# A change to a kernel

A Trainium2 kernel in raw Bass. Each change is traced through the code before it is run; then its result is given, and at the end why.

## The inputs

The reference program's inputs, by name, type and shape:

~~~text
L0_attn_hidden_states: float32 [1, 1024, 512]
L0_attn_Wq_a: float32 [512, 192]
L0_attn_q_a_ln_w: float32 [192]
L0_attn_Wq_b: float32 [192, 6144]
L0_attn_Wkv_a: float32 [512, 128]
L0_attn_kv_a_ln_w: float32 [64]
L0_attn_Wkv_b: float32 [64, 8192]
L0_attn_Wo: float32 [4096, 512]
L0_ffn_weight: float32 [512, 512]
L0_ffn_bias: float32 [512]
L0_ffn_lora_A: float32 [3, 16, 512]
L0_ffn_lora_B: float32 [3, 512, 16]
L0_ffn_lora_start_indices: int32 [4]
L1_attn_wq: float32 [512, 512]
L1_attn_bq: float32 [512]
L1_attn_wk: float32 [512, 128]
L1_attn_bk: float32 [128]
L1_attn_wv: float32 [512, 128]
L1_attn_bv: float32 [128]
L1_ffn_weight: float32 [512, 512]
L2_attn_w_q: float32 [512, 512]
L2_attn_w_k: float32 [512, 512]
L2_attn_w_v: float32 [512, 512]
L2_attn_w_o: float32 [512, 512]
L2_ffn_gate_w: float32 [1376, 512]
L2_ffn_up_w: float32 [1376, 512]
L2_ffn_down_w: float32 [512, 1376]
L2_ffn_gate_scale: float32 []
L2_ffn_up_scale: float32 []
L2_ffn_down_scale: float32 []
L3_attn_w_down: float32 [128, 512]
L3_attn_b_down: float32 [128]
L3_attn_w_up: float32 [512, 128]
L3_attn_b_up: float32 [512]
L3_attn_gate1: float32 []
L3_attn_hy_in_w: float32 [552, 128]
L3_attn_hy_conv_w: float32 [288, 1, 7]
L3_attn_hy_conv_b: float32 [288]
L3_attn_hy_dt_bias: float32 [4]
L3_attn_hy_A_log: float32 [4]
L3_attn_hy_D: float32 [4]
L3_attn_hy_fcD_w: float32 [4, 256]
L3_attn_hy_norm_w: float32 [256]
L3_attn_hy_out_w: float32 [128, 256]
L3_ffn_gate_w: float32 [8, 512]
L3_ffn_base_w: float32 [512, 512]
L3_ffn_base_b: float32 [512]
L3_ffn_lora_A: float32 [8, 16, 512]
L3_ffn_lora_B: float32 [8, 512, 16]
~~~

## The kernel

This version passes the check below. Parts that the changes do not touch are left out, as marked.

~~~python
from contextlib import ExitStack
import numpy as np
import concourse.bass as bass
from concourse import mybir
P = 128
T = 1024
NT = T // P
D = 512
KC = D // P
LN_EPS = 1e-5
ALU = mybir.AluOpType
ACT = mybir.ActivationFunctionType
AX = mybir.AxisListType
# ... lines 14 to 19 left out
class Chip:
# ... lines 21 to 26 left out
        self.ident = self.sb("ident", [P, P])
# ... lines 28 to 34 left out
        self.ps = ctx.enter_context(nc.psum_tensor("ps", [P, 8, 512], F32))
        self.count = {}
        self.sems = {}
    def sb(self, name, shape, dt=F32):
        return self.ctx.enter_context(self.nc.sbuf_tensor(name, shape, dt))
# ... lines 40 to 57 left out
    s_load, _ = chip.shared("x_moved", 48)
# ... lines 59 to 70 left out
class Norms:
    GPSIMD_SUMS = (0, 1)
    def __init__(self, chip, residual, last, f_rows=None):
        self.chip, self.residual, self.last = chip, residual, last
# ... lines 75 to 82 left out
        chip.spent(ln_stats=4 * N, ln_prepared=2 * N, ln_pow=N, ln_applied=N, ln_scaled=2 * N,
                   ln_added=len(self.GPSIMD_SUMS) * residual,
                   ln_summed=(NT // 2 - len(self.GPSIMD_SUMS)) * residual)
# ... lines 86 to 90 left out
    def vector(self, dve, k):
        chip, nc = self.chip, self.chip.nc
        s_stats, s_prepared, s_scaled, s_summed = (
            chip.sem("ln_" + n) for n in ("stats", "prepared", "scaled", "summed"))
        if self.residual and k >= 2 and k - 2 not in self.GPSIMD_SUMS:
            pair = slice(2 * (k - 2), 2 * (k - 2) + 2)
# ... lines 97 to 99 left out
        for n, p in self.steps[k]:
# ... lines 101 to 105 left out
            done = self.count("stats", (n, p), 4)
# ... lines 107 to 112 left out
            pair = slice(2 * p, 2 * p + 2)
# ... lines 114 to 117 left out
    def gpsimd(self, pool):
        chip, nc = self.chip, self.chip.nc
        s_prepared, s_pow, s_applied, s_scaled, s_added = (
            chip.sem("ln_" + n) for n in ("prepared", "pow", "applied", "scaled", "added"))
        def add(p):
            pool.wait_ge(s_scaled, self.count("scaled", (0, p), 2))
            pair = slice(2 * p, 2 * p + 2)
            nc.gpsimd.tensor_tensor(chip.x[:, pair, :], chip.x[:, pair, :], chip.f[:, pair, :],
                                    ALU.add).then_inc(s_added, 1)
        for k, step in enumerate(self.steps):
            for n, p in step:
                pair = slice(2 * p, 2 * p + 2)
# ... lines 130 to 138 left out
        chip, nc = self.chip, self.chip.nc
# ... lines 140 to 151 left out
        chip = self.chip
# ... lines 153 to 159 left out
    chip.normed = True
    f_rows = chip.sem("f_rows")
    norms = Norms(chip, True, chip.last, (f_rows, chip.base("f_rows")))
    chip.spent(f_rows=NT)
    return f_rows, norms
def renorm(chip, name, add_f, loads=None):
    nc, ps, f = chip.nc, chip.ps, chip.f
    norms = None if chip.normed else Norms(chip, bool(add_f), False)
    chip.normed = False
# ... lines 169 to 203 left out
    chip.spent(ln_turned=NT)
# ... lines 205 to 222 left out
def l0_ffn(chip, add_f, W, bias, A, B, starts, want):
    nc, ps, yT = chip.nc, chip.ps, chip.yT
# ... lines 225 to 227 left out
    s_m, s_low, s_lowT = (chip.sem("l0f_" + n) for n in ("mask", "low", "lowT"))
    with ExitStack() as mem:
# ... lines 230 to 237 left out
        lowT = mem.enter_context(nc.sbuf_tensor("l0f_lowT", [NA * R, T], F32))
# ... lines 239 to 294 left out
    nc, ps, yT = chip.nc, chip.ps, chip.yT
# ... lines 296 to 365 left out
    nc, ps, yT = chip.nc, chip.ps, chip.yT
# ... lines 367 to 454 left out
def l3_attn(chip, add_f, WD, bd, WU, bu, gate, IN, conv_w, conv_b, Dh, FCD, norm_w, OUT):
    nc, ps, yT = chip.nc, chip.ps, chip.yT
    DIN, NH = 2 * P, 4
    s_pr, s_e = (chip.sem("l3a_" + n) for n in ("prepared", "gate_exp"))
    s_pe, s_act, s_dve, s_pool = (chip.sem("l3a_" + n) for n in ("pe_done", "act_done", "dve_done", "pool_done"))
    with ExitStack() as mem:
        def sb(name, shape, dt=F32):
            return mem.enter_context(nc.sbuf_tensor("l3a_" + name, shape, dt))
# ... lines 463 to 476 left out
        ones = sb("ones", [P, 2])
# ... lines 478 to 539 left out
        chip.spent(l3a_pe_done=2)
# ... lines 541 to 657 left out
def l3_ffn(chip, add_f, GT, W, bias, A, B, iota):
    nc, ps, yT = chip.nc, chip.ps, chip.yT
    E, R = 8, 16
    s_w, b_w = chip.shared("weights_loaded", 16 * 6)
    s_low, s_r, s_e, s_lw, s_t, s_lT = (
        chip.sem("l3f_" + n) for n in ("low", "route", "exp", "weighted", "turned", "lowT"))
    with ExitStack() as mem:
        def sb(name, shape, dt=F32):
            return mem.enter_context(nc.sbuf_tensor("l3f_" + name, shape, dt))
# ... lines 667 to 692 left out
        with nc.Block() as block:
            @block.tensor
            def _(pe):
# ... lines 696 to 707 left out
                for t in range(NT):
                    if t == 0:
                        pe.wait_ge(s_lT, 2)
                    bank = (6, 7, 0, 1, 2, 3, 4, 5)[t]
# ... lines 712 to 773 left out
GROUP = 4
GROUPS = HEADS // GROUP
HALVES = 2
SPAN = T // HALVES
UNITS = GROUPS * HALVES
QT = NT // HALVES
STEPS = NT * 2
PAIRS_OF_MAX = 2 * QT * 2
SLOTS = 3
RING = 2
ST_BANKS = 3
MAX_ROW = 3 * HD
EXT = MAX_ROW + 1
AHEAD = 8
# ... lines 788 to 790 left out
def rows_out(chip, name, W):
    nc, ps, f, yT = chip.nc, chip.ps, chip.f, chip.yT
    s_w, b_w = chip.shared("weights_loaded", 16)
    s_row, b_row = chip.shared("rows", NT)
    s_t, s_c = (chip.sem(name + n) for n in ("_out_turned", "_out_copied"))
# ... lines 796 to 835 left out
def split_qk(chip, name, mem, a, kv_heads, rope, add_f, q_dram, k_dram, wv, bv, vext):
    nc, ps, yT = chip.nc, chip.ps, chip.yT
    NV = kv_heads * HD
    def sb(n, shape, dt=F32):
        return mem.enter_context(nc.sbuf_tensor(f"{name}_{n}", shape, dt))
# ... lines 841 to 866 left out
    tiles = [(u, i) for u, unit in enumerate(units) for i in range(len(unit[2]))]
    s_mm, b_mm = chip.shared("sa_qk", len(tiles))
    s_high, b_high = chip.shared("sa_qk_high", len(tiles))
    s_low, b_low = chip.shared("sa_qk_low", len(tiles))
# ... lines 871 to 883 left out
    renorm(chip, name, add_f, loads=loads)
# ... lines 885 to 891 left out
    with nc.Block() as block:
        @block.tensor
        def _(pe):
            pe.wait_ge(s_w, b_w + 16 * NL)
            for u, (w, _, cols, _, M, _) in enumerate(units):
                for i, col in enumerate(cols):
                    bank = (4 * (u % 2) + 2 * i) if rope else 2 * (u % 2)
# ... lines 899 to 909 left out
        def _(act):
            n = 0
            for u, (_, b, cols, bc, M, _) in enumerate(units):
                if rope:
                    for i in range(2):
# ... lines 915 to 918 left out
                        bank = 4 * (u % 2) + 2 * i
# ... lines 920 to 973 left out
    nc, ps, f = chip.nc, chip.ps, chip.f
# ... lines 975 to 985 left out
def attend(chip, name, mem, kv_heads, q_dram, k_dram, wv, bv, vext):
    nc, ps, f = chip.nc, chip.ps, chip.f
# ... lines 988 to 990 left out
    def sb(n, shape, dt=F32):
        return mem.enter_context(nc.sbuf_tensor(f"{name}_{n}", shape, dt))
# ... lines 993 to 995 left out
    prob = sb("prob", [P, 4, GROUP, SPAN])
    osb = sb("osb", [P, SPAN])
    mx = sb("mx", [P, 2, 2, 2, QT, 2])
    mcol = sb("mcol", [P, 4 * QT])
    mrow = sb("mrow", [4 * QT, P], F32R)
# ... lines 1001 to 1007 left out
    s_mm, b_mm = chip.shared("sa_max_scores", UNITS * PAIRS_OF_MAX)
    s_red, b_red = chip.shared("sa_reduced", UNITS * PAIRS_OF_MAX)
    s_neg, b_neg = chip.shared("sa_negated", UNITS)
    s_mt, b_mt = chip.shared("sa_max_turned", UNITS)
    s_mrow, b_mrow = chip.shared("sa_max_rows", UNITS)
    s_st, b_st = chip.shared("sa_scores", UNITS * STEPS)
    s_exp, b_exp = chip.shared("sa_exps", 2 * UNITS * STEPS)
# ... lines 1015 to 1044 left out
    def banks(job):
        first = ST_BANKS + 2 * (ring_of[job] % RING)
# ... lines 1047 to 1060 left out
    def place(m):
        u, i = divmod(m, PAIRS_OF_MAX)
        p, rest = divmod(i, QT * 2)
# ... lines 1064 to 1077 left out
    with nc.Block() as block:
        @block.sync
        def _(sp):
            def load(g):
                s, slot = loaded[g % SLOTS][0], g % SLOTS
                for hf in range(2):
                    heads = slice(g * GROUP + hf, (g + 1) * GROUP, 2)
                    sp.dma_start(q_bits[64 * hf:64 * hf + 2 * HD, slot, :, :], q_dram[:, heads, :]).then_inc(s, 16)
                    sp.dma_start(q_bits[64 * hf + 2 * HD:64 * hf + 3 * HD, slot, :, :], q_dram[0:HD, heads, :]).then_inc(s, 16)
                    if not OWN_KEYS:
                        heads = slice(g, g + 1)
# ... lines 1089 to 1113 left out
        def _(pe):
            def max_pair(m):
                u, p, t, c = place(m)
                g, half = divmod(u, HALVES)
                slot, qt = g % SLOTS, half * QT + t
# ... lines 1119 to 1124 left out
                    mm = nc.tensor.matmul(banks(("pair", m))[:, hf, :], q[rows, slot, p, qt * P:(qt + 1) * P],
                                          k[rows, slot, p % KP, 512 * c:512 * c + 512], start=True, stop=True)
# ... lines 1127 to 1138 left out
            def scores(at):
# ... lines 1140 to 1150 left out
            def pv(u, j, c):
# ... lines 1152 to 1193 left out
        def _(act):
            def max_out(u):
# ... lines 1196 to 1199 left out
                nc.scalar.copy(mrow[:], banks(("turn", u))[0:4 * QT, 0, 0:P]).then_inc(s_mrow, 1)
            def o_out(n):
                act.wait_ge(s_pv, b_pv + NT * (n + 1))
                nc.scalar.copy(osb[:], O).then_inc(s_oev, 1)
            if bv is None:
                for t in range(NT):
                    act.wait_ge(s_v, b_v + t + 1)
                    nc.scalar.copy(vext[:, t, :, 0:HD], v_rows(t)).then_inc(s_vout, 1)
            max_out(0)
            for at in range(TOTAL):
                u, j, p = step_of(at)
                act.wait_ge(s_st, b_st + at + 1)
# ... lines 1212 to 1214 left out
                for hf in range(2):
                    nc.scalar.activation(prob[:, j % 4, 2 * p + hf, :], st(at, hf), ACT.Exp,
                                         scale=SCALE).then_inc(s_exp, 1)
# ... lines 1218 to 1224 left out
        def _(dve):
            def v_out(t):
                dve.wait_ge(s_v, b_v + t + 1)
                nc.vector.tensor_tensor(vext[:, t, :, 0:HD], v_rows(t), bv[:].rearrange("p (h e) -> p h e", e=HD),
                                        ALU.add).then_inc(s_vout, 1)
            def reduce_pair(m):
                u, p, t, c = place(m)
                dve.wait_ge(s_mm, b_mm + m + 1)
                nc.vector.tensor_reduce(mx[:, u % 2, :, p, t, c], banks(("pair", m)), AX.X, ALU.max).then_inc(s_red, 1)
                if (m + 1) % PAIRS_OF_MAX == 0:
                    dve.wait_ge(s_red, b_red + m + 1)
                    nc.vector.tensor_reduce(mcol[:], mx[:, u % 2].rearrange("p a b t c -> p (a b t) c"), AX.X, ALU.max,
                                            negate=True).then_inc(s_neg, 1)
            def finish(n):
                g, half = divmod(n, HALVES)
                dve.wait_ge(s_ot, b_ot + n + 1)
                both = banks(("out", n))[:, 0, :].rearrange("p (t h e) -> p t h e", h=GROUP, e=2 * HD)
                nc.vector.reciprocal(rden[:, n % 2], both[:, :, :, HD]).then_inc(s_rd, 1)
                dve.wait_ge(s_rd, b_rd + n + 1)
                rows = f[:, half * QT:(half + 1) * QT, g * GROUP * HD:(g + 1) * GROUP * HD]
                nc.vector.tensor_tensor(rows.rearrange("p t (h e) -> p t h e", e=HD), both[:, :, :, 0:HD],
                                        rden[:, n % 2].unsqueeze(3).broadcast_to([P, QT, GROUP, HD]),
                                        ALU.mult).then_inc(s_out, 1)
            for m in max_at[-1]:
                reduce_pair(m)
                if bv is not None and m % 2 == 0 and 0 < m <= PAIRS_OF_MAX:
                    v_out(m // 2 - 1)
            for at in range(TOTAL):
# ... lines 1253 to 1255 left out
                if n is not None:
                    finish(n)
            finish(UNITS - 1)
# ... lines 1259 to 1263 left out
MAX_CHUNKS = []
for _qt in range(NT):
    if _qt < 4:
        MAX_CHUNKS.append((_qt, 0, P * (_qt + 1), P * _qt))
    else:
        MAX_CHUNKS.append((_qt, 0, 512, None))
        MAX_CHUNKS.append((_qt, 1, P * (_qt - 3), P * (_qt - 4)))
NMAX = len(MAX_CHUNKS)
def l0_attn(chip, add_f, a):
    nc, ps = chip.nc, chip.ps
# ... lines 1274 to 1276 left out
    with ExitStack() as mem:
        k_high = mem.enter_context(nc.sbuf_tensor("l0a_k_high", [P, T], F32R))
        k_low = mem.enter_context(nc.sbuf_tensor("l0a_k_low", [P, T], F32R))
# ... lines 1280 to 1284 left out
        with ExitStack() as both:
# ... lines 1286 to 1288 left out
            with ExitStack() as parts:
                pe_high, pe_low, pe_rest = (
                    parts.enter_context(nc.sbuf_tensor("l0a_" + n, [P, MLA_HEADS * ROPE], F32R))
                    for n in ("pe_high", "pe_low", "pe_rest"))
                with ExitStack() as temp:
                    latents(chip, temp, add_f, a, qT0, qT1, kT, k_high, k_low, cext, pe_high, pe_low, pe_rest)
                with ExitStack() as temp:
                    mla_queries(chip, temp, a, qT0, qT1, pe_high, pe_low, pe_rest, q_dram, wo, q32, s_q, h, cext)
            with ExitStack() as temp:
                mla_heads(chip, temp, h, k_high, k_low, q_dram, q32, s_q, o_dram, s_in, s_stored)
# ... lines 1299 to 1303 left out
        s_high, s_low, s_used = (chip.sem("l0a_" + n) for n in ("high_parts", "low_parts", "pair_used"))
        s_row, b_row = chip.shared("rows", NT)
        s_f, norms = stage_norms(chip)
        with nc.Block() as block:
            @block.sync
            def _(sp):
                for i in range(3, PAIRS):
                    sp.wait_ge(s_low, 2 * (i - 3) + 1)
# ... lines 1312 to 1316 left out
            def _(pe):
                def product(t, i, last):
                    rows = slice(t * P, (t + 1) * P)
                    for k, (oo, ww) in enumerate(((o_high, w_high), (o_low, w_high), (o_high, w_low))):
                        mm = nc.tensor.matmul(ps[:, t, :], oo[:, i % 2, rows], ww[:, i % 2, :],
                                              start=i == 0 and k == 0, stop=last and k == 2)
                    return mm
                for i in range(PAIRS - 2):
                    pe.wait_ge(s_low, 2 * i + 2)
# ... lines 1326 to 1328 left out
                pe.wait_ge(s_low, 2 * PAIRS)
# ... lines 1330 to 1333 left out
            def _(act):
                for i in range(PAIRS):
# ... lines 1336 to 1338 left out
                    nc.scalar.copy(o_high[:, i % 2, :], o[:, i % 3, :]).then_inc(s_high, 1)
                    nc.scalar.copy(w_high[:, i % 2, :], wo[:, i, :]).then_inc(s_high, 1)
# ... lines 1341 to 1345 left out
            def _(dve):
                for i in range(PAIRS):
                    dve.wait_ge(s_high, 2 * i + 1)
                    nc.vector.tensor_tensor(o_low[:, i % 2, :], o[:, i % 3, :], o_high[:, i % 2, :],
                                            ALU.subtract).then_inc(s_low, 1)
                    dve.wait_ge(s_high, 2 * i + 2)
                    nc.vector.tensor_tensor(w_low[:, i % 2, :], wo[:, i, :], w_high[:, i % 2, :],
                                            ALU.subtract).then_inc(s_low, 1)
# ... lines 1354 to 1360 left out
def latents(chip, mem, add_f, a, qT0, qT1, kT, k_high, k_low, cext, pe_high, pe_low, pe_rest):
    nc, ps, yT = chip.nc, chip.ps, chip.yT
    NW = Q_RANK + KV_RANK + ROPE
    def sb(n, shape, dt=F32):
        return mem.enter_context(nc.sbuf_tensor("l0a_" + n, shape, dt))
# ... lines 1366 to 1377 left out
    s_mm, s_sq, s_ms, s_rs, s_qn, s_kf, s_rt, s_z, s_t, s_c = (
# ... lines 1379 to 1393 left out
    with nc.Block() as block:
        @block.tensor
        def _(pe):
            pe.wait_ge(s_w, b_w + 80)
            for t in range(NT):
# ... lines 1399 to 1401 left out
                mm.then_inc(s_mm, 1)
# ... lines 1403 to 1405 left out
            for b in range(3):
                for t in range(NT):
                    src = kf[:, t, :] if b == 2 else qn[:, t, b * P:(b + 1) * P]
                    mm = nc.tensor.transpose(ps[:, 2 * b + t // 4, (t % 4) * P:(t % 4 + 1) * P], src, chip.ident[:])
                mm.then_inc(s_t, 1)
        @block.scalar
        def _(act):
            act.wait_ge(s_pe_in, 32)
            nc.scalar.copy(pe_high[:], pe0[:]).then_inc(s_pe_high, 1)
            nc.scalar.copy(pe_rest[0:64, :], pe1[:]).then_inc(s_pe_high, 1)
            for t in range(NT):
                act.wait_ge(s_mm, t + 1)
# ... lines 1418 to 1433 left out
            nc.scalar.copy(k_high[:], kT).then_inc(s_c, 1)
# ... lines 1435 to 1442 left out
        def _(dve):
# ... lines 1444 to 1448 left out
            dve.wait_ge(s_mm, NT)
# ... lines 1450 to 1452 left out
            for k, (x, y) in enumerate(((ra, cos), (rb, sin), (ra, sin), (rb, cos))):
                nc.vector.tensor_tensor(tmp[:, k], x, y[:], ALU.mult).then_inc(s_rt, 1)
            dve.wait_ge(s_rt, 4)
            nc.vector.tensor_tensor(kf[:, :, KV_RANK:KV_RANK + HALF], tmp[:, 0], tmp[:, 1], ALU.subtract).then_inc(s_kf, 1)
            nc.vector.tensor_tensor(kf[:, :, KV_RANK + HALF:P], tmp[:, 2], tmp[:, 3], ALU.add).then_inc(s_kf, 1)
            for k, n in enumerate((Q_RANK, KV_RANK)):
                nc.vector.tensor_scalar(ms[:, k, :], ss[:, k, :], 1.0 / n, RMS_EPS, ALU.mult, ALU.add).then_inc(s_ms, 1)
            dve.wait_ge(s_rs, 1)
            for t in range(NT):
                dve.wait_ge(s_qn, t + 1)
                nc.vector.scalar_tensor_tensor(out=kf[:, t, 0:KV_RANK], in0=ps[:, t, Q_RANK:Q_RANK + KV_RANK],
                                               scalar=rs[:, 1, t:t + 1], in1=wkv[:], op0=ALU.mult,
                                               op1=ALU.mult).then_inc(s_kf, 1)
# ... lines 1466 to 1470 left out
            dve.wait_ge(s_c, 1)
            nc.vector.tensor_tensor(k_low[:], kT, k_high[:], ALU.subtract)
class HeadTiles:
    CV = KV_RANK + 2
    def __init__(self, nc, mem):
# ... lines 1476 to 1486 stand in the diff
    def sb(n, shape, dt=F32):
        return mem.enter_context(nc.sbuf_tensor("l0q_" + n, shape, dt))
    SLOTS = 3
    spare = chip.f[:].rearrange("p t d -> p (t d)")
    cos, sin = spare[:, 2 * T:3 * T], sb("sin", [P, T])
# ... lines 1492 to 1499 left out
    s_st = [chip.sem(f"l0q_stored{i}") for i in range(2)]
    s_c, s_hq = chip.sem("l0q_tables"), chip.sem("l0q_heads_high")
# ... lines 1502 to 1514 left out
    with nc.Block() as block:
        @block.sync
        def _(sp):
# ... lines 1518 to 1525 left out
            def store(p):
                two = q_dram[2 * p:2 * p + 2]
                sp.wait_ge(s_act, 6 * p + 8)
                for i in range(2):
                    sp.dma_start(two[i, 0:KV_RANK, :], q_lat[64 * i:64 * i + 64, p % 2, :]).then_inc(s_st[p % 2], 16)
                sp.wait_ge(s_pool, 2 * p + 2)
                for i in range(2):
                    sp.dma_start(two[i, KV_RANK:P, :], q_pe[64 * i:64 * i + 64, p % 2, :]).then_inc(s_st[p % 2], 16)
            load(0)
            for i in range(2):
                sp.dma_start(cos[64 * i:64 * i + 64, :], a["l0a_cosT"]).then_inc(s_c, 16)
                sp.dma_start(sin[64 * i:64 * i + 64, :], a["l0a_sinT"]).then_inc(s_c, 16)
# ... lines 1538 to 1544 stand in the diff
                    sp.wait_ge(s_st[0], 64)
                    for i in range(2):
                        sp.dma_start(q32[:, i, :], q_dram[i]).then_inc(s_q[i], 16)
                if p + SLOTS < PAIRS:
                    sp.wait_ge(s_pe, vo_at(p))
                    load(p + SLOTS)
            for i in range(2):
                sp.wait_ge(s_st[i], 64 * (PAIRS // 2))
        @block.tensor
        def _(pe):
# ... lines 1555 to 1562 left out
            def project(banks, high, low, rest):
                for c in range(2):
# ... lines 1565 to 1568 left out
                    nc.tensor.matmul(banks[:, c, :], rest, n_high[:, 1, cut], start=False, stop=False)
                    mm = nc.tensor.matmul(banks[:, c, :], rest, n_low[:, 1, cut], start=False, stop=True)
# ... lines 1571 to 1574 left out
            for p in range(PAIRS):
                s = p % SLOTS
                pair = slice(P * p, P * p + P)
# ... lines 1578 to 1580 left out
                project(pe_banks(p), pe_high[:, pair], pe_low[:, pair], pe_rest[:, pair]).then_inc(s_pe, 1)
# ... lines 1582 to 1593 left out
        def _(act):
            def absorbed(p):
                act.wait_ge(s_pe, absorbed_at(p))
                nc.scalar.copy(ab_high[:], AB[:, 0:P]).then_inc(s_act, 1)
                nc.scalar.copy(ab_rest[0:64, :], AB[0:64, P:2 * P]).then_inc(s_act, 1)
            nc.scalar.copy(n_high[:, 0, :], qT0).then_inc(s_act, 1)
            for i in range(2):
                nc.scalar.copy(n_high[64 * i:64 * i + 64, 1, :], qT1[0:64, :]).then_inc(s_act, 1)
            absorbed(0)
            for p in range(PAIRS):
# ... lines 1604 to 1607 left out
                for i in range(2):
                    nc.scalar.copy(turned[32 * i:32 * i + 32, p % 2, :], raw[32 - 32 * i:64 - 32 * i, :]).then_inc(s_act, 1)
                act.wait_ge(s_pe, 4 * p + 3)
                if p >= 2:
                    act.wait_ge(s_st[p % 2], 64 * (p // 2))
                nc.scalar.copy(q_lat[:, p % 2, :], wide(LAT)).then_inc(s_act, 1)
# ... lines 1614 to 1616 left out
                nc.scalar.copy(wo[:, p, :], VO).then_inc(s_act, 1)
                if p in (LATE, LATE + 1):
                    i = p - LATE
                    act.wait_ge(s_q[i], 16)
                    nc.scalar.copy(heads.q_high[:, i, :], q32[:, i, :]).then_inc(s_hq, 1)
                if p == LATE + 2:
# ... lines 1623 to 1633 stand in the diff
                nc.gpsimd.tensor_tensor(turned[0:64, b, :], turned[0:64, b, :], sin[0:64, :], ALU.mult).then_inc(s_pool, 1)
                pool.wait_ge(s_pool, 2 * p + 1)
                pool.wait_ge(s_dve, 5 * p + 8)
                if p >= 2:
                    pool.wait_ge(s_st[b], 64 * (p // 2))
                nc.gpsimd.tensor_tensor(q_pe[:, b, :], straight[:, b, :], turned[:, b, :], ALU.add).then_inc(s_pool, 1)
        @block.vector
        def _(dve):
# ... lines 1642 to 1644 left out
                nc.vector.tensor_tensor(ab_rest[64:128, :], AB[0:64, P:2 * P], ab_rest[0:64, :],
                                        ALU.subtract).then_inc(s_dve, 1)
            dve.wait_ge(s_act, 1)
            nc.vector.tensor_tensor(n_low[:, 0, :], qT0, n_high[:, 0, :], ALU.subtract).then_inc(s_dve, 1)
            dve.wait_ge(s_act, 2)
            for i in range(2):
# ... lines 1651 to 1657 stand in the diff
                dve.wait_ge(s_pe, 4 * p + 2)
                if p >= 2:
                    dve.wait_ge(s_pool, 2 * p - 2)
                for i in range(2):
                    nc.vector.tensor_tensor(turned[64 + 32 * i:96 + 32 * i, b, :], raw[96 - 32 * i:128 - 32 * i, :],
                                            sin[64 + 32 * i:96 + 32 * i, :], ALU.mult).then_inc(s_dve, 1)
                dve.wait_ge(s_act, 6 * p + 7)
                nc.vector.tensor_tensor(straight[:, b, :], raw, cos, ALU.mult).then_inc(s_dve, 1)
                if p + 1 < PAIRS:
                    absorbed(p + 1)
                if p in (LATE + 1, LATE + 2):
                    i = p - LATE - 1
                    dve.wait_ge(s_hq, i + 1)
                    nc.vector.tensor_tensor(heads.q_low[:, i, :], q32[:, i, :], heads.q_high[:, i, :], ALU.subtract)
                if p == LATE + 3:
                    dve.wait_ge(s_hq, 3)
                    nc.vector.tensor_tensor(heads.c_low[:], cext[:, :, 0:heads.CV], heads.c_high[:], ALU.subtract)
                    nc.vector.tensor_copy(heads.unit[:], chip.ident[:])
                    nc.vector.tensor_copy(heads.mask[:], heads.mask16[:])
def mla_heads(chip, mem, tiles, k_high, k_low, q_dram, q32, s_q, o_dram, s_in, s_ost):
    nc, ps = chip.nc, chip.ps
# ... lines 1679 to 1686 stand in the diff
    rbc = sb("recip_rows", [KV_RANK, T])
    p_high, p_low = sb("p_high", [P, 4, T], F32R), sb("p_low", [P, 4, T], F32R)
    oT = sb("o_pair", [P, T])
# ... lines 1690 to 1705 stand in the diff
        return [(max(P * j, 512 * c), 512 * c + 512) for c in range(2) if P * j < 512 * c + 512]
    with nc.Block() as block:
        @block.sync
        def _(sp):
            def load(n, par, early=False):
                if not early:
                    sp.wait_ge(s_low, n - 3)
                sp.dma_start(q32[:, par, :], q_dram[bass.ds(n, 1)].rearrange("h p t -> p (h t)")).then_inc(s_q[par], 16)
            def store_pair(pair, heads):
                sp.wait_ge(s_on, heads)
                sp.dma_start(o_dram[pair].rearrange("a p t -> p (a t)"), oT[:]).then_inc(s_ost, 16)
            def spread(h, done_pair=None):
                sp.wait_ge(s_os, h + 1)
                sp.dma_start(rows8[:], osum[KV_RANK:KV_RANK + 1, :]).then_inc(s_r8, 16)
                if done_pair is not None:
                    store_pair(bass.ds(done_pair, 1), h)
                sp.wait_ge(s_rd, h + 1)
                sp.dma_start(recip_row.rearrange("(p c) -> p c", p=P), recip8[:]).then_inc(s_rst, 16)
                sp.wait_ge(s_rst, h * 16 + 16)
                sp.dma_start(rbc[:], recip_row.partition_broadcast(KV_RANK)).then_inc(s_rb, 16)
            load(2, 0, True)
            load(3, 1, True)
            load(4, 0)
            spread(0)
            with sp.Fori(0, NH // 2 - 3) as i:
                load(i * 2 + 5, 1)
                spread(i * 2 + 1)
                load(i * 2 + 6, 0)
                spread(i * 2 + 2, i)
            load(NH - 1, 1)
            spread(NH - 5)
            for h in range(NH - 4, NH):
                spread(h, None if h % 2 else h // 2 - 1)
            sp.wait_ge(s_pl, NH * NT)
            sp.wait_ge(s_ost, 16 * (PAIRS - 1))
            for i in range(3):
                sp.dma_start(chip.yT[:, i, :], o_dram[i]).then_inc(s_in[i], 16)
            store_pair(bass.ds(PAIRS - 1, 1), NH)
        @block.tensor
        def _(pe):
            def max_chunk(h, par, n, first=False, ready=False):
                b = bank(par, n)
                qt, c, width, dg = MAX_CHUNKS[n]
                if n == 0:
# ... lines 1750 to 1760 stand in the diff
                                      start=True, stop=dg is None)
                if dg is not None:
                    mm = nc.tensor.matmul(b[:, dg:dg + P], unit[:], mask[:], start=False, stop=True)
# ... lines 1764 to 1783 stand in the diff
            def pv(h, j):
                pe.wait_ge(s_ph, h * NT + j + 1)
                pe.wait_ge(s_pl, h * NT + j + 1)
                for lo, hi in spans(j):
                    for k, (cc, pp) in enumerate(((c_high, p_high), (c_low, p_high), (c_high, p_low))):
# ... lines 1789 to 1800 stand in the diff
                        max_chunk(h + 2, par, part)
                for j in range(NT):
                    if j < NT - 1:
# ... lines 1804 to 1810 stand in the diff
                        scores(h + 1, 1 - par, j + 2 - NT, ready=first)
                    if j == NT - 1:
                        chunks(j, 0)
                    chunks(j, 1)
                    if j == TURN_STEP and not last:
                        max_turn(h + 1, 1 - par)
                    if j == 1 and not first:
                        pe.wait_ge(s_os, h)
                    if j:
                        pv(h, j - 1)
                    chunks(j, 2)
            for n in range(NMAX):
                max_chunk(0, 0, n, True, True)
            max_turn(0, 0)
            for n in range(AHEAD):
                max_chunk(1, 1, n, False, True)
            scores(0, 0, 0, True)
            scores(0, 0, 1, True)
            head(0, 0, first=True)
            with pe.Fori(0, NH // 2 - 2) as i:
                head(i * 2 + 1, 1)
                head(i * 2 + 2, 0)
            head(NH - 3, 1)
            head(NH - 2, 0, no_second=True)
            head(NH - 1, 1, last=True, no_second=True)
            pv(NH - 1, NT - 1)
        @block.gpsimd
        def _(pool):
            def head(h):
                for j in range(NT):
                    pool.wait_ge(s_ph, h * NT + j + 1)
                    nc.gpsimd.tensor_tensor(p_low[:, j % 4, P * j:T], prob[:, j % 4, P * j:T],
                                            p_high[:, j % 4, P * j:T], ALU.subtract).then_inc(s_pl, 1)
            with pool.Fori(0, NH) as h:
                head(h)
        @block.scalar
        def _(act):
# ... lines 1848 to 1859 stand in the diff
                            act.wait_ge(s_on, h - 1)
                        lift(h - 1)
                    act.wait_ge(s_exp, h * NT + j + 1)
# ... lines 1863 to 1880 stand in the diff
        def _(dve):
            def rest(n, par):
# ... lines 1883 to 1901 stand in the diff
            def finish(h, par, pair, stored=True):
                dve.wait_ge(s_rb, h * 16 + 16)
                if par == 0 and stored:
# ... lines 1905 to 1928 stand in the diff
        chip.out = out
        start(chip, a["x"])
        add_f = False
        for layer in LAYERS:
            chip.last = layer == LAYERS[-1]
# ... lines 1934 to 1957 left out
def kernel(**inputs):
# ... lines 1959 to 1963 left out
    h = {"x": g["L0_attn_hidden_states"], "ident": _np.eye(P, dtype=_np.float32)}
# ... lines 1965 to 2002 left out
    if "L0_attn" in LAYERS:
# ... lines 2004 to 2012 left out
        h.update(l0a_wa=_np.concatenate([g[p + "Wq_a"], wkva[:, :KV_RANK], wkva[:, KV_RANK:][:, turn]], 1),
# ... lines 2014 to 2018 left out
                 l0a_diag=_np.repeat(_np.eye(NT, dtype=_np.float32)[:, :, None], P, 2),
# ... lines 2020 to 2033 left out
~~~

## The check

Each version is built for the chip and then run in the instruction-level simulator with its race detector on. The run must end, and the outputs must be finite and agree with the reference within bounds. A version can fail by a data race, a semaphore race, a deadlock, NaN or inf, wrong values, a read of memory that it has not written, or a refusal by the build. The simulator fills memory that was never written with NaN and refuses most reads of bytes that still belong to an earlier tile.

## Change 1, to the kernel above

~~~diff
--- before.py
+++ after.py
@@ -1476,11 +1476,10 @@
         def sb(n, shape, dt=F32):
             return mem.enter_context(nc.sbuf_tensor("l0a_" + n, shape, dt))
         self.q_high, self.q_low = sb("q_high", [P, 2, T], F32R), sb("q_low", [P, 2, T], F32R)
-        self.unit, self.mask, self.ones = sb("unit", [P, P], F32R), sb("mask", [P, P], F32R), sb("ones", [P, P], F32R)
+        self.unit, self.mask = sb("unit", [P, P], F32R), sb("mask", [P, P], F32R)
         self.c_high, self.c_low = sb("c_high", [P, NT, self.CV], F32R), sb("c_low", [P, NT, self.CV], F32R)
-        self.mrow = sb("mrow", [P, 2, T], F32R)
-        self.mx, self.mcol = sb("mx", [P, NT, 2]), sb("mcol0", [P, P])
-        self.diag = sb("diag", [NT, NT, P])
+        self.mrows = sb("mrows", [P, 2, T])
+        self.mx, self.mcol = sb("mx", [P, NT, 2]), sb("mcol0", [P, NT], F32R)
         self.mask16 = sb("mask16", [P, P], BF16)
 def mla_queries(chip, mem, a, qT0, qT1, pe_high, pe_low, pe_rest, q_dram, wo, q32, s_q, heads, cext):
     nc, ps = chip.nc, chip.ps
@@ -1538,7 +1537,6 @@
             load(1)
             load(2)
             sp.dma_start(heads.mask16[:], a["l0a_mask"]).then_inc(s_c, 16)
-            sp.dma_start(heads.diag[:], a["l0a_diag"]).then_inc(s_c, 16)
             for p in range(PAIRS):
                 store(p)
                 if p == 2:
@@ -1623,11 +1621,8 @@
                     nc.scalar.copy(heads.c_high[:], cext[:, :, 0:heads.CV]).then_inc(s_hq, 1)
         @block.gpsimd
         def _(pool):
-            nc.gpsimd.memset(heads.mrow[:].bitcast(F32), 0.0)
-            nc.gpsimd.memset(heads.ones[:].bitcast(F32), 1.0)
-            nc.gpsimd.memset(heads.mcol[:], 0.0)
             nc.gpsimd.memset(heads.mx[:, 0:4, 1], -3.0e38)
-            pool.wait_ge(s_c, 96)
+            pool.wait_ge(s_c, 80)
             for p in range(PAIRS):
                 b = p % 2
                 pool.wait_ge(s_act, 6 * p + 7)
@@ -1651,7 +1646,7 @@
                 nc.vector.tensor_tensor(n_low[64 * i:64 * i + 64, 1, :], qT1[0:64, :], n_high[0:64, 1, :],
                                         ALU.subtract).then_inc(s_dve, 1)
             absorbed(0)
-            dve.wait_ge(s_c, 96)
+            dve.wait_ge(s_c, 80)
             for p in range(PAIRS):
                 b = p % 2
                 raw = wide(pe_banks(p))
@@ -1679,8 +1674,7 @@
     prob = chip.yT
     CV = tiles.CV
     q_high, q_low, c_high, c_low = tiles.q_high, tiles.q_low, tiles.c_high, tiles.c_low
-    unit, mask, ones, mrow, mx, mcol, diag = (tiles.unit, tiles.mask, tiles.ones, tiles.mrow, tiles.mx, tiles.mcol,
-                                              tiles.diag)
+    unit, mask, mrows, mx, mcol = tiles.unit, tiles.mask, tiles.mrows, tiles.mx, tiles.mcol
     SCALE = float(NOPE + ROPE) ** -0.5
     def sb(n, shape, dt=F32):
         return mem.enter_context(nc.sbuf_tensor("l0a_" + n, shape, dt))
@@ -1690,16 +1684,19 @@
     osum = sb("osum", [KV_RANK + 1, T])
     rows8, recip8 = sb("rows8", [P, NT]), sb("recip8", [P, NT])
     recip_row = nc.dram_tensor("l0a_recip_row", (T,), F32).ap()
-    (s_high, s_mm, s_red, s_neg, s_mt, s_mrow,
+    (s_high, s_mm, s_red, s_neg, s_mt, s_mrow, s_less,
      s_low, s_st, s_exp, s_pv, s_os, s_r8, s_rd, s_rst, s_rb, s_on) = (chip.sem("l0h_" + n) for n in (
          "q_high",
-         "max_scores", "reduced", "negated", "max_turned", "max_rows", "q_low", "scores", "exps", "pv", "o_out", "sums_spread", "recip", "recip_stored",
+         "max_scores", "reduced", "negated", "max_turned", "max_rows", "less_max", "q_low", "scores", "exps", "pv", "o_out", "sums_spread", "recip", "recip_stored",
          "recip_loaded", "o_done"))
     ST = [ps[:, 0:2, :].rearrange("p b n -> p (b n)"), ps[:, 2:4, :].rearrange("p b n -> p (b n)")]
     O = ps[:, 4:6, :].rearrange("p b n -> p (b n)")
+    MAXIMA = ps[:, 6:8, :].rearrange("p b n -> p (b n)")
     s_ph, s_pl = (chip.sem("l0h_" + n) for n in ("exps_high", "exps_low"))
     NH = MLA_HEADS
     OV = O[0:CV, :]
+    PLAN = [(3, 4, 5, 6), (6, 7, 8, 9), (9, 10, 11, 12)]
+    AHEAD = 3
     def bank(par, n):
         return ps[:, 6 + (par + n) % 2, :]
     def spans(j):
@@ -1750,11 +1747,8 @@
                     if not ready:
                         pe.wait_ge(s_high, h - 1)
                     if not first:
-                        pe.wait_ge(s_red, h * NMAX)
-                elif n == 1:
-                    if not first:
                         pe.wait_ge(s_mrow, h)
-                else:
+                elif n >= 2:
                     pe.wait_ge(s_red, h * NMAX + n - 1)
                 mm = nc.tensor.matmul(b[:, 0:width], q_high[:, par, qt * P:(qt + 1) * P],
                                       k_high[:, 512 * c:512 * c + width],
@@ -1764,20 +1758,20 @@
                 mm.then_inc(s_mm, 1)
             def max_turn(h, par):
                 pe.wait_ge(s_neg, h + 1)
-                nc.tensor.transpose(bank(par, NMAX)[:, 0:P], mcol[:], chip.ident[:]).then_inc(s_mt, 1)
+                for t in range(NT):
+                    mm = nc.tensor.matmul(MAXIMA[:, t * P:(t + 1) * P], mcol[:, t:t + 1].broadcast_to([P, P]), unit[:],
+                                          start=True, stop=True)
+                mm.then_inc(s_mt, 1)
             def scores(h, par, j, ready=False):
-                if j == 0:
-                    pe.wait_ge(s_mrow, h + 1)
-                    if not ready:
-                        pe.wait_ge(s_low, h - 1)
+                if j == 0 and not ready:
+                    pe.wait_ge(s_low, h - 1)
                 for lo, hi in spans(j):
                     out = ST[j % 2][:, lo:hi]
                     diagonal = lo == P * j
                     keys = slice(j * P, (j + 1) * P)
                     nc.tensor.matmul(out, k_high[:, keys], q_high[:, par, lo:hi], start=True, stop=False)
                     nc.tensor.matmul(out, k_high[:, keys], q_low[:, par, lo:hi], start=False, stop=False)
-                    nc.tensor.matmul(out, k_low[:, keys], q_high[:, par, lo:hi], start=False, stop=False)
-                    mm = nc.tensor.matmul(out, ones[:], mrow[:, par, lo:hi], start=False, stop=not diagonal)
+                    mm = nc.tensor.matmul(out, k_low[:, keys], q_high[:, par, lo:hi], start=False, stop=not diagonal)
                     if diagonal:
                         mm = nc.tensor.matmul(ST[j % 2][:, lo:lo + P], mask[:], unit[:], start=False, stop=True)
                 mm.then_inc(s_st, 1)
@@ -1789,12 +1783,10 @@
                         mm = nc.tensor.matmul(OV[:, lo:hi], cc[:, j, :], pp[:, j % 4, lo:hi], start=j == 0 and k == 0,
                                               stop=k == 2 and j == (3 if hi == 512 else NT - 1))
                 mm.then_inc(s_pv, 1)
-            PLAN = [(3, 4, 5, 6), (6, 7, 8, 9), (9, 10, 11, 12)] + [(NMAX,) * 4] * 4
-            AHEAD = 3
             TURN_STEP = 3
             def head(h, par, first=False, last=False, no_second=False):
                 def chunks(j, part):
-                    if j < NT - 1 and not last:
+                    if j < len(PLAN) and not last:
                         for n in range(PLAN[j][part], PLAN[j][part + 1]):
                             max_chunk(h + 1, 1 - par, n)
                     if j == NT - 1 and not no_second:
@@ -1804,7 +1796,7 @@
                         chunks(j, 0)
                     if j == 0 and not first:
                         pv(h - 1, NT - 1)
-                    pe.wait_ge(s_exp, h * NT + j + 1)
+                    pe.wait_ge(s_less, h * NT + j + 1)
                     if j + 2 < NT:
                         scores(h, par, j + 2)
                     elif not last:
@@ -1848,12 +1840,13 @@
             def cast(par, turn):
                 act.wait_ge(s_q[par], turn * 16 + 16)
                 nc.scalar.copy(q_high[:, par, :], q32[:, par, :]).then_inc(s_high, 1)
-            def head(h, par, next_turn, first, second=False):
+            def maxima(h, par):
+                act.wait_ge(s_mt, h + 1)
+                nc.scalar.copy(mrows[:, par, :], MAXIMA).then_inc(s_mrow, 1)
+            def head(h, par, next_turn, first, second=False, last=False):
                 for j in range(NT):
-                    act.wait_ge(s_st, h * NT + j + 1)
-                    if not (first and j < 4):
-                        act.wait_ge(s_pl, h * NT + j - 3)
-                    nc.scalar.activation(prob[:, j % 4, P * j:T], ST[j % 2][:, P * j:T], ACT.Exp,
+                    act.wait_ge(s_less, h * NT + j + 1)
+                    nc.scalar.activation(prob[:, j % 4, P * j:T], prob[:, j % 4, P * j:T], ACT.Exp,
                                          scale=SCALE).then_inc(s_exp, 1)
                     if j == 0 and not first:
                         if not second:
@@ -1863,18 +1856,21 @@
                     if not (first and j < 4):
                         act.wait_ge(s_pv, h * NT + j - 3)
                     nc.scalar.copy(p_high[:, j % 4, P * j:T], prob[:, j % 4, P * j:T]).then_inc(s_ph, 1)
+                    if j == 4 and not last:
+                        maxima(h + 1, 1 - par)
                 if next_turn is not None:
                     cast(par, next_turn)
             def lift(h):
                 act.wait_ge(s_pv, h * NT + NT)
                 nc.scalar.copy(osum[:], O[0:KV_RANK + 1, :]).then_inc(s_os, 1)
+            maxima(0, 0)
             head(0, 0, 1, True)
             head(1, 1, 1, False, second=True)
             with act.Fori(1, NH // 2 - 1) as i:
                 head(i * 2, 0, i + 1, False)
                 head(i * 2 + 1, 1, i + 1, False)
             head(NH - 2, 0, None, False)
-            head(NH - 1, 1, None, False)
+            head(NH - 1, 1, None, False, last=True)
             act.wait_ge(s_on, NH - 1)
             lift(NH - 1)
         @block.vector
@@ -1883,19 +1879,22 @@
                 dve.wait_ge(s_high, n - 1)
                 nc.vector.tensor_tensor(q_low[:, par, :], q32[:, par, :], q_high[:, par, :],
                                         ALU.subtract).then_inc(s_low, 1)
-            def prepare(h, par, done=None):
-                for n, (qt, c, width, _) in enumerate(MAX_CHUNKS):
-                    if n == 6 and done is not None:
-                        invert(done)
-                    dve.wait_ge(s_mm, h * NMAX + n + 1)
-                    nc.vector.tensor_reduce(mx[:, qt, c:c + 1], bank(par, n)[:, 0:width], AX.X,
-                                            ALU.max).then_inc(s_red, 1)
+            def reduce_chunk(h, par, n):
+                qt, c, width, _ = MAX_CHUNKS[n]
+                dve.wait_ge(s_mm, h * NMAX + n + 1)
+                nc.vector.tensor_reduce(mx[:, qt, c:c + 1], bank(par, n)[:, 0:width], AX.X, ALU.max).then_inc(s_red, 1)
+            def negate(h):
                 dve.wait_ge(s_red, h * NMAX + NMAX)
-                nc.vector.tensor_reduce(mcol[:, 0:NT], mx[:], AX.X, ALU.max, negate=True).then_inc(s_neg, 1)
-                dve.wait_ge(s_mt, h + 1)
-                nc.vector.tensor_tensor(mrow[0:NT, par, :].rearrange("r (t q) -> r t q", t=NT),
-                                        bank(par, NMAX)[0:NT, 0:P].unsqueeze(1).broadcast_to([NT, NT, P]), diag[:],
-                                        ALU.mult).then_inc(s_mrow, 1)
+                nc.vector.tensor_reduce(mcol[:], mx[:], AX.X, ALU.max, negate=True).then_inc(s_neg, 1)
+            def less_max(h, par, j, first=False):
+                dve.wait_ge(s_st, h * NT + j + 1)
+                if j == 0:
+                    dve.wait_ge(s_mrow, h + 1)
+                if not (first and j < 4):
+                    dve.wait_ge(s_ph, h * NT + j - 3)
+                    dve.wait_ge(s_pl, h * NT + j - 3)
+                nc.vector.tensor_tensor(prob[:, j % 4, P * j:T], ST[j % 2][:, P * j:T], mrows[:, par, P * j:T],
+                                        ALU.add).then_inc(s_less, 1)
             def invert(h):
                 dve.wait_ge(s_r8, h * 16 + 16)
                 nc.vector.reciprocal(recip8[:], rows8[:]).then_inc(s_rd, 1)
@@ -1905,24 +1904,46 @@
                     dve.wait_ge(s_ost, pair * 16)
                 nc.vector.tensor_tensor(oT[64 * par:64 * par + 64, :],
                                         osum[0:KV_RANK, :], rbc[:], ALU.mult).then_inc(s_on, 1)
-            prepare(0, 0)
-            prepare(1, 1)
-            rest(2, 0)
-            prepare(2, 0, 0)
-            finish(0, 0, 0, stored=False)
-            rest(3, 1)
-            prepare(3, 1, 1)
-            finish(1, 1, 0)
-            with dve.Fori(1, NH // 2 - 1) as i:
-                rest(i * 2 + 2, 0)
-                prepare(i * 2 + 2, 0, i * 2)
-                finish(i * 2, 0, i)
-                rest(i * 2 + 3, 1)
-                prepare(i * 2 + 3, 1, i * 2 + 1)
-                finish(i * 2 + 1, 1, i)
-            for h in (NH - 2, NH - 1):
-                invert(h)
-                finish(h, h % 2, NH // 2 - 1)
+            def head(h, par, pair, first=False, second=False, last=False, no_second=False):
+                for j in range(NT):
+                    if not last and j < len(PLAN):
+                        reduce_chunk(h + 1, 1 - par, PLAN[j][0])
+                    if j + 2 < NT:
+                        less_max(h, par, j + 2, first)
+                    elif not last:
+                        less_max(h + 1, 1 - par, j + 2 - NT)
+                    if not last and j < len(PLAN):
+                        for n in range(PLAN[j][0] + 1, PLAN[j][3]):
+                            reduce_chunk(h + 1, 1 - par, n)
+                    if j == 1 and not first:
+                        invert(h - 1)
+                    if j == len(PLAN) - 1 and not last:
+                        negate(h + 1)
+                    if j == 4 and not (first or last):
+                        rest(h + 1, 1 - par)
+                    if j == 5 and not first:
+                        finish(h - 1, 1 - par, pair, stored=not second)
+                    if j == NT - 1 and not no_second:
+                        for n in range(AHEAD):
+                            reduce_chunk(h + 2, par, n)
+            for n in range(NMAX):
+                reduce_chunk(0, 0, n)
+            negate(0)
+            for n in range(AHEAD):
+                reduce_chunk(1, 1, n)
+            less_max(0, 0, 0, True)
+            less_max(0, 0, 1, True)
+            head(0, 0, None, first=True)
+            head(1, 1, 0, second=True)
+            head(2, 0, 0)
+            with dve.Fori(1, NH // 2 - 2) as i:
+                head(i * 2 + 1, 1, i)
+                head(i * 2 + 2, 0, i)
+            head(NH - 3, 1, NH // 2 - 2)
+            head(NH - 2, 0, NH // 2 - 2, no_second=True)
+            head(NH - 1, 1, NH // 2 - 1, last=True, no_second=True)
+            invert(NH - 1)
+            finish(NH - 1, 1, NH // 2 - 1)
 def program(nc, a, out):
     with ExitStack() as ctx:
         chip = Chip(nc, ctx, a)
~~~

### Trace

**Step 1. The diff in order.**
- HeadTiles: drops `ones`, `mrow` and `diag`. Adds `mrows` [P,2,T] F32. `mcol` becomes [P,NT] F32R.
- mla_queries: drops the diag DMA and three memsets. The `s_c` waits go 96→80.
- mla_heads names: new `s_less`; `MAXIMA` = banks 6 and 7; PLAN and AHEAD are hoisted.
- `max_chunk` waits: chunk 0 waits only on `s_mrow`, chunk 1 on nothing, later chunks on `s_red`.
- `max_turn`: eight broadcast matmuls into `MAXIMA`.
- `scores`: the `ones`×`mrow` product and the `s_mrow` wait are gone.
- PE `head`: waits on `s_less` instead of `s_exp`.
- ACT: new `maxima`; the exp runs in place on `prob`; its `s_pl` wait is gone.
- DVE: `prepare` is replaced by `reduce_chunk`, `negate`, `less_max` and a new `head` that places `invert`, `rest` and `finish`.
- The SP and gpsimd streams of mla_heads are unchanged.

**Step 2. Counts of `s_c`.** cos and sin take two DMAs each, 64 in all, and mask16 adds 16, giving 80. Both waits match. The total of tile space falls (`diag`, `ones` and most of `mcol` go), so no sum is needed.

**Step 3. Does the new maximum broadcast compute the right thing?** A matmul is `lhsT.T @ rhs`. With lhsT[k,m] = mcol[k,t] for every m, and rhs = identity, out[m,n] = mcol[n,t]. Columns t*128..t*128+127 therefore hold the negated maximum of query t*128+n on every partition. Each output is 128 columns; t=0..3 fall in bank 6 and t=4..7 in bank 7. Every output starts its own group, and none accumulates over another, so clearing of the written bits does no harm. `mcol` is fully written by `negate`, so the dropped memset is not missed. Both operands are F32R. The Trainium skill does not say that a stationary operand may not have step 0.

**Step 4. Banks 6 and 7.** NMAX = 4 + 8 = 12. Chunks 0..2 run ahead and PLAN gives 3..11. `max_turn(h)` waits `s_neg >= h+1`, and `negate` waits for all 12 reductions, so both banks are read out. Chunk 0 of head h waits `s_mrow >= h`, met once ACT copied MAXIMA of head h-1. Chunk 1 follows on the same PE queue, whose wait is already past. Chunk 2 waits `s_red >= 12h+1`, which frees the bank of chunk 0. No conflict remains here.

**Step 5. `mcol`, `mx` and `mrows`.** Could `negate(h+1)` overwrite `mcol` under `max_turn(h)`? The chunks of h+1 follow `s_mrow >= h+1`, hence `s_mt >= h+1`, and `negate` follows their reductions. `mrows[par]` is rewritten by `maxima(h+1)` after ACT saw `s_less >= 8h+5`; the last reader, `less_max(h-1, ., 7)`, was increment 8h. Both are ordered.

**Step 6. `prob` and ST.** `less_max(h,j)` overwrites slot j%4, last used at index 8h+j-4. It waits `s_ph` and `s_pl` >= 8h+j-3, which covers the copy and the gpsimd read, and thereby replaces ACT's dropped wait. `scores(h,j+2)` reuses ST[j%2] after `s_less >= 8h+j+1`, and `less_max` is now the reader. `less_max` takes one PSUM input and one SBUF input, a legal pair.

**Step 7. Start-up.** DVE: `reduce_chunk(0,0..11)`, `negate(0)`, then three chunks of head 1. PE: 12 chunks, `max_turn(0)`, then chunk 0 of head 1, waiting `s_mrow >= 1` from ACT's `maxima(0,0)`, which waits `s_mt >= 1`. This proceeds. In head 0 on DVE, `first=True` skips `invert`, `rest` and `finish`. At j=2 comes `negate(1)`; PE turns it at j=3, and ACT copies at j=4. At j=6 DVE does `less_max(1,1,0)`, waiting `s_mrow >= 2`, which is met. At the end of head 0 ACT casts q_high for head 2, needing `s_q[0] >= 32`; `load(2, 0, True)` is early and supplies it. At j=7 DVE reduces chunks 0..2 of head 2. So head 0 ends with `s_high` = 1 and `s_low` = 0, since `rest` has not run at all.

**Step 8. Head 1 against the SP stream.** Question: who supplies `s_r8` for the first `invert`? On DVE in `head(1, 1, 0, second=True)`, j=1 runs
`if j == 1 and not first: invert(h - 1)`,
so `dve.wait_ge(s_r8, 16)`. Only `spread` increments it, with `sp.dma_start(rows8[:], ...).then_inc(s_r8, 16)`.
SP issues, in order, `load(2, 0, True)`, `load(3, 1, True)`, `load(4, 0)`, `spread(0)`. `load(4, 0)` is not early, so SP first waits `s_low >= 4-3 = 1`.
`s_low` is incremented only by `rest`. The first `rest` is `rest(2, 0)`, from
`if j == 4 and not (first or last): rest(h + 1, 1 - par)`
with h=1, three trips after `invert(0)` in the same DVE stream.
The cycle is closed: DVE at `s_r8 >= 16` needs SP's `spread(0)`; SP at `s_low >= 1` needs DVE's `rest(2, 0)`; `rest(2, 0)` is behind `invert(0)`.

**Step 9. Can anything else break the cycle?** `s_low` here is `l0h_q_low`, created in this function; mla_queries increments other semaphores, and its own q_low subtraction has no increment. The removed code had `rest(2, 0)` ahead of `prepare(2, 0, 0)`, whose n==6 trip called `invert(0)`, so SP was released first. The SP queue takes its waits in program order, and so does DVE. No schedule avoids this, as no value in the cycle depends on timing.

**Step 10. Remaining places.** The loop shows the same pattern: `load(5, 1)` waits `s_low >= 2` from `rest(3)` at j=4 of head 2, while `spread(1)` after it is needed at j=1 of head 2. ACT's `lift(2-1)` waits `s_on >= 1` from `finish(0)` at j=5 of head 1, consistent by itself. PE's head 1 would stop soon after, at `s_less`. Calls to `finish` use pairs 0, 0, then i, i, and the end matches NH//2-1.

**Step 11. Weighing.** Buffer orders and banks close in steps 4 to 6. A build refusal of the zero-step stationary operand or of the F32R maximum has no support in the lines. The cycle of step 8 is certain and is met in head 1 before any output exists. The forecast is that the run hangs, with DVE on `s_r8` and SP on `s_low`.

Verdict before the run: it deadlocks (chance of passing: 3 in 100).

### Result

The version deadlocked.

~~~text
DeadlockException: Deadlock detected!
simulate(): machine quiescent with 13 timeline(s) still parked — deadlock:
  Core 0: DVE waits for SP, SP waits for DVE.
  The program has branches, so an instruction said to be still to come may never run.
  Core 0: DVE is stuck at I-3168 (Reciprocal, kernel.py:1900): l0h_sums_spread (Sem153) is 0 and must be >= 16. SP I-1574 (DMACopy, kernel.py:1716) would add 16, but comes 1 instruction after I-1572, where SP is stuck; 7 more instructions would add to it.
  Core 0: SP is stuck at I-1572 (DMACopy, kernel.py:1710): l0h_q_low (Sem148) is 0 and must be >= 1. DVE I-3190 (TensorTensor, kernel.py:1880) would add 1, but comes 11 instructions after I-3168, where DVE is stuck; 5 more instructions would add to it.
  Core 0: PE is stuck at I-1989 (Matmult, kernel.py:1753): l0h_reduced (Sem143) is 33 and mu
~~~

## Trying a fix

Step 8 found this fault. DVE at the `Reciprocal` is `invert(0)`, with `l0h_sums_spread` at 0 of 16; SP at `load(4, 0)` has `l0h_q_low` at 0 of 1. The repair must put `rest(h + 1, 1 - par)` before `invert(h - 1)` in every head, curing step 10's loop too.

~~~diff
--- before.py
+++ after.py
@@ -1920,5 +1920,5 @@
                     if j == len(PLAN) - 1 and not last:
                         negate(h + 1)
-                    if j == 4 and not (first or last):
+                    if j == 0 and not (first or last):
                         rest(h + 1, 1 - par)
                     if j == 5 and not first:
~~~

At j=0 `rest(h + 1, 1 - par)` releases `load(h + 3)`, then `spread(h - 1)`, before `invert(h - 1)` at j=1. Its `s_high >= h` is already implied by the reduced chunk 0 of head h+1. The `q_low` slot is free, since `less_max(h, par, 0)` waited for a score after all those of head h-1. Counts and space do not change. What remains is a hidden fault in later heads or values; the traced waits close. Chance of passing: 88 in 100.

The patched version passed the check.

The run confirms that the order closes and that the check finds no second fault behind the hang; the patched version was not run on a chip. The patch cures: all waits stay. It gives up only the later place of the `q_low` subtraction, now ahead of `less_max(h, par, 3)`. Just above `invert` at j == 1 would also do. "in every head" is too wide: heads 0 and NH-1 run no `rest`, and in heads NH-3 and NH-2 no `load(h + 3)` exists to be released, so the cycle does not need the order there. "must" is too strong: by the code, putting SP's `spread` ahead of the `load` that precedes it would also uncross the two waits.

## Why change 1 failed

The messages show the deciding rule: each engine's own stream stops at its unmet wait, so two crossed waits never clear. Before the change, DVE's order of `rest` and `invert` matched SP's order of load and spread, which kept these lines safe. A chip would hang too, since the Trainium skill's page on debugging hangs lists an unsatisfiable set of semaphore waits as a cause. The chip was not run.

The trace in hindsight. The verdict was right, and step 8 decided it.

Step 10 is false in "PE's head 1 would stop soon after, at `s_less`". DVE had already issued `less_max` for j=2 and j=3 of head 1, so `s_less` reaches 12 and PE's need of 11 at j=2 is met. PE parks on `l0h_reduced` at 33, which is 12 + 12 + 9 reductions. By the code, chunk 11 of head 2 needs 34; the printed message is cut before that value.

Step 10's loop case, `load(5, 1)` before `spread(1)`, is a real second instance. The patched version cures it with the same line, since the `head` that runs in the prologue also runs in the loop. The build took the step-0 stationary operand of step 3.

Step 1 is too narrow in "chunk 0 waits only on `s_mrow`": unless `ready` is set, chunk 0 still waits `s_high >= h - 1`, a line that the diff keeps. This does not touch the cycle.

To carry over. When a change reorders work inside one engine's stream, here `invert` ahead of `rest`, compare the new order of its waits and increments with the stream of each engine that answers it, changed or not, at the prologue, in the loop and at the tail.
